# Edge loop of the GAT kernel: window-index loads on TensorE and VectorE, order of the z matmuls and the logit transpose, and VectorE's waits on its own results

A Trainium2 kernel in raw Bass, reviewed for correctness before it was run.

## The reference

~~~python
import numpy as np
import jax
import jax.numpy as jnp
def _softmax(x, axis=-1):
    return jax.nn.softmax(x, axis=axis)
def _gelu(x):
    return jax.nn.gelu(x, approximate=True)
def _silu(x):
    return jax.nn.silu(x)
def _sigmoid(x):
    return jax.nn.sigmoid(x)
def _layernorm(x, axis=-1, eps=1e-05):
    m = jnp.mean(x, axis=axis, keepdims=True)
    v = jnp.var(x, axis=axis, keepdims=True)
    return (x - m) / jnp.sqrt(v + eps)
def _scatter_add(tgt, idx, src, axis=0):
    return tgt.at[idx].add(src)
def _segment_sum(src, seg, n):
    return jax.ops.segment_sum(src, seg, n)
kernel_name = 'mk_gnn_preln_d1_gnn_r8_a548f8'
def setup_inputs(seed: int=0):
    np.random.seed(seed)
    _w = jnp.asarray
    def _rec_inputs():
        import jax
        import jax.numpy as jnp
        _gk = jax.random.key(seed)
        x = -0.0002117 + 1 * jax.random.normal(jax.random.fold_in(_gk, 1), (6250, 256), jnp.float32)
        _s = jax.random.randint(jax.random.fold_in(_gk, 2), (100000,), 0, 6250, jnp.int32)
        _d = jax.random.randint(jax.random.fold_in(_gk, 3), (100000,), 0, 6250, jnp.int32)
        _loop = jnp.arange(6250, dtype=jnp.int32)
        src = jnp.concatenate([_s, _d, _loop])
        dst = jnp.concatenate([_d, _s, _loop])
        _o = jnp.argsort(dst, stable=True)
        src = src[_o]
        dst = dst[_o]
        edge_attr_32 = jax.random.uniform(jax.random.fold_in(_gk, 12), (206250, 32), jnp.float32, 0.0, 1)
        return (x, src, dst, edge_attr_32)
    x, src, dst, edge_attr_32 = _rec_inputs()
    def _L0_gnn_setup():
        import jax, jax.numpy as jnp
        import numpy as np
        N = 12500
        E = 200000
        D_NODE = 256
        D_MSG = 128
        D_RBF = 32
        H = 8
        D_HEAD = D_MSG // H
        key = jax.random.key(seed)
        ks = jax.random.split(key, 12)
        x = jax.random.normal(ks[0], (N, D_NODE), dtype=jnp.float32)
        rbf = jax.random.uniform(ks[1], (E, D_RBF), dtype=jnp.float32)
        dst = jax.random.randint(ks[2], (E,), 0, N)
        r = jax.random.randint(ks[3], (E,), 1, N)
        src = (dst + r) % N
        edge_index = jnp.stack([src, dst]).astype(jnp.int64)
        batch = jnp.zeros((N,), dtype=jnp.int64)
        s = 0.05
        W_n2m = jax.random.normal(ks[4], (D_MSG, D_NODE), dtype=jnp.float32) * s
        W_r2m = jax.random.normal(ks[5], (D_MSG, D_RBF), dtype=jnp.float32) * s
        Wl = jax.random.normal(ks[6], (D_MSG, D_MSG), dtype=jnp.float32) * s
        bl = jnp.zeros((D_MSG,), dtype=jnp.float32)
        Wr = jax.random.normal(ks[7], (D_MSG, D_MSG), dtype=jnp.float32) * s
        br = jnp.zeros((D_MSG,), dtype=jnp.float32)
        We = jax.random.normal(ks[8], (D_MSG, D_MSG), dtype=jnp.float32) * s
        att = jax.random.normal(ks[9], (H, D_HEAD), dtype=jnp.float32) * s
        bias = jnp.zeros((D_MSG,), dtype=jnp.float32)
        W_m2n = jax.random.normal(ks[10], (D_NODE, D_MSG), dtype=jnp.float32) * s
        return {'x': x, 'rbf': rbf, 'edge_index': edge_index, 'batch': batch, 'W_n2m': W_n2m, 'W_r2m': W_r2m, 'Wl': Wl, 'bl': bl, 'Wr': Wr, 'br': br, 'We': We, 'att': att, 'bias': bias, 'W_m2n': W_m2n}
    _L0_gnn_all = _L0_gnn_setup()
    _L0_gnn_in = {k: v for k, v in _L0_gnn_all.items() if k in ('W_n2m', 'W_r2m', 'Wl', 'bl', 'Wr', 'br', 'We', 'att', 'bias', 'W_m2n')}
    del _L0_gnn_all
    return {'x': x, 'src': src, 'dst': dst, 'edge_attr_32': edge_attr_32, 'L0_gnn_W_n2m': _L0_gnn_in['W_n2m'], 'L0_gnn_W_r2m': _L0_gnn_in['W_r2m'], 'L0_gnn_Wl': _L0_gnn_in['Wl'], 'L0_gnn_bl': _L0_gnn_in['bl'], 'L0_gnn_Wr': _L0_gnn_in['Wr'], 'L0_gnn_br': _L0_gnn_in['br'], 'L0_gnn_We': _L0_gnn_in['We'], 'L0_gnn_att': _L0_gnn_in['att'], 'L0_gnn_bias': _L0_gnn_in['bias'], 'L0_gnn_W_m2n': _L0_gnn_in['W_m2n']}
def reference(x, src, dst, edge_attr_32, L0_gnn_W_n2m, L0_gnn_W_r2m, L0_gnn_Wl, L0_gnn_bl, L0_gnn_Wr, L0_gnn_br, L0_gnn_We, L0_gnn_att, L0_gnn_bias, L0_gnn_W_m2n):
    import jax
    import jax.numpy as jnp
    def _L0_gnn_ref(x, rbf, edge_index, batch, W_n2m, W_r2m, Wl, bl, Wr, br, We, att, bias, W_m2n):
        import jax, jax.numpy as jnp
        import numpy as np
        N = 12500
        E = 200000
        D_NODE = 256
        D_MSG = 128
        D_RBF = 32
        H = 8
        D_HEAD = D_MSG // H
        n = x.shape[0]
        h, d = att.shape
        xm = x @ W_n2m.T
        ea = rbf @ W_r2m.T
        src, dst = (edge_index[0], edge_index[1])
        deg = jax.ops.segment_sum(jnp.ones((ea.shape[0],), ea.dtype), dst, num_segments=n)
        loop_attr = jax.ops.segment_sum(ea, dst, num_segments=n) / jnp.maximum(deg, 1.0)[:, None]
        loop_idx = jnp.arange(n, dtype=src.dtype)
        src_f = jnp.concatenate([src, loop_idx])
        dst_f = jnp.concatenate([dst, loop_idx])
        ea_f = jnp.concatenate([ea, loop_attr], axis=0)
        xl = (xm @ Wl.T + bl).reshape(n, h, d)
        xr = (xm @ Wr.T + br).reshape(n, h, d)
        e = (ea_f @ We.T).reshape(-1, h, d)
        u = jax.nn.leaky_relu(xl[src_f] + xr[dst_f] + e, 0.2)
        logits = jnp.einsum('ehd,hd->eh', u, att)
        mx = jax.ops.segment_max(logits, dst_f, num_segments=n)
        p = jnp.exp(logits - mx[dst_f])
        denom = jax.ops.segment_sum(p, dst_f, num_segments=n)
        alpha = p / denom[dst_f]
        msg = xl[src_f] * alpha[:, :, None]
        out = jax.ops.segment_sum(msg, dst_f, num_segments=n).reshape(n, h * d) + bias
        return out @ W_m2n.T
    edge_index = jnp.stack([src, dst])
    batch0 = jnp.zeros((6250,), jnp.int32)
    h = jnp.maximum(_layernorm(x, axis=-1), 0.0)
    x = x + _L0_gnn_ref(h, edge_attr_32, edge_index, batch0, L0_gnn_W_n2m, L0_gnn_W_r2m, L0_gnn_Wl, L0_gnn_bl, L0_gnn_Wr, L0_gnn_br, L0_gnn_We, L0_gnn_att, L0_gnn_bias, L0_gnn_W_m2n)
    return x
_drawn_inputs = setup_inputs
def setup_inputs(seed=0):
    import zlib
    import numpy as np
    out = dict(_drawn_inputs(seed))
    spreads = {'L0_gnn_bl': (0.0, 0.1), 'L0_gnn_br': (0.0, 0.8), 'L0_gnn_bias': (0.0, 0.1)}
    factors = {'edge_attr_32': 8.0,
     'L0_gnn_W_r2m': 8.0,
     'L0_gnn_Wr': 8.0,
     'L0_gnn_We': 8.0,
     'L0_gnn_att': 8.0}
    for name, (base, spread) in spreads.items():
        noise = np.random.default_rng([zlib.crc32(name.encode()), seed]).standard_normal(out[name].shape)
        drawn = base * np.exp(spread * noise) if base else spread * noise
        out[name] = jnp.asarray(drawn.astype(out[name].dtype))
    for name, factor in factors.items():
        out[name] = (out[name] * factor).astype(out[name].dtype)
    return out
~~~

## The kernel before

This version passed the check below.

Parts that the change does not touch are left out, as marked.

~~~python
from contextlib import ExitStack
import numpy as np
import concourse.bass as bass
from concourse import mybir
FP32, BF16, I32 = mybir.dt.float32, mybir.dt.bfloat16, mybir.dt.int32
ALU, ACT, AX = mybir.AluOpType, mybir.ActivationFunctionType, mybir.AxisListType
P = 128
N, D_NODE, D_MSG, D_RBF, HEADS = 6250, 256, 128, 32, 8
D_HEAD = D_MSG // HEADS
E = 206250
TILES = 4
GROUP = TILES * P
GROUPS = -(-E // GROUP)
OVERLAP = GROUPS * GROUP - E
WINDOWS = -(-N // P)
LAST_ROWS = N - (WINDOWS - 1) * P
STEPS = GROUPS + WINDOWS - 1
CHUNKS = -(-GROUPS // P)
ROW = D_MSG + HEADS
PARTS = 3
HC = D_HEAD + 1
MSG = HEADS * HC
CNT = MSG + 1
AGG = CNT + D_RBF
MAXIMA = TILES * HEADS
FILLED = 72
BIG = 2.0 ** 100
NO_NODE = 1 << 20
X_LIMIT = 60.0
EPS = 1e-5
SLOPE = 0.2
RING = 8
UNROLL = 8
META = 3 * TILES
XCHUNKS = 6
WRING = 4
FB = 7
FBATCH = WINDOWS // FB
# ... lines 39 to 48 left out
def inside(j, count):
    return not isinstance(j, int) or 0 <= j < count
def one(k):
    return slice(k, k + 1) if isinstance(k, int) else bass.DynSlice(k, 1)
def parts_of(parts, w, i):
    return parts[:, one(w), i].rearrange("p a d -> p (a d)")
def settled(eng, value):
    return value if isinstance(value, int) else eng.snap(eng.to_reg(value))
def high(words):
    return words.bitcast(BF16).rearrange("p (c two) -> p c two", two=2)[:, :, 1]
def at(tile, w):
    if isinstance(w, int):
        return tile[:, w]
    return tile[:, bass.DynSlice(w, 1), :].rearrange("p a d -> p (a d)")
def gat_kernel(nc, x, src, dst, edge_attr, W_n2m, W_r2m, Wl, bl, Wr, br, We, att, bias, W_m2n, out):
    xl_table = nc.dram_tensor("xl_table", (WINDOWS * P, ROW), FP32, kind="Internal").ap()
    xr_table = nc.dram_tensor("xr_table", (WINDOWS * P, ROW), FP32, kind="Internal").ap()
    meta_dram = nc.dram_tensor("meta_dram", (GROUPS, P, META), I32, kind="Internal").ap()
    starts_dram = nc.dram_tensor("starts_dram", (GROUPS, TILES, P), FP32, kind="Internal").ap()
    with ExitStack() as ctx:
        def sb(name, shape, dt=FP32):
            return ctx.enter_context(nc.sbuf_tensor(name, shape, dt))
# ... lines 71 to 82 left out
        banks = ctx.enter_context(nc.psum_tensor("banks", [P, 8, 512], FP32))
# ... lines 84 to 94 left out
def prologue(nc, banks, xl_table, meta_dram, starts_dram, inputs,
# ... lines 96 to 101 left out
    with ExitStack() as ctx:
        def sb(name, shape, dt=FP32):
            return ctx.enter_context(nc.sbuf_tensor(name, shape, dt))
        def sem(name):
            return ctx.enter_context(nc.semaphore(name))
# ... lines 107 to 194 left out
        def _(pool):
            nc.gpsimd.memset(ones[:], 1.0).then_inc(ones_ready, 1)
            nc.gpsimd.memset(ident[:], 0.0).then_inc(ident_zero, 1)
            nc.gpsimd.memset(x_sb[:, full_w, :], 0.0).then_inc(x_tail_zero, 1)
            nc.gpsimd.memset(masked[:], NO_NODE).then_inc(mask_ready, 1)
# ... lines 200 to 206 left out
            pool.wait_ge(ident_ready, 1)
            nc.gpsimd.tensor_copy(ident16[:], ident[:]).then_inc(ident16_ready, 1)
        @block.scalar
        def _(act):
# ... lines 211 to 240 left out
            for w, s, _ in sweep(act, -2, WRING, WINDOWS - 2, WINDOWS + 2, WRING):
                if inside(w + 2, WINDOWS):
                    if inside(w, WINDOWS):
                        act.wait_ge(hT_done, w + 1)
                    nc.scalar.activation(h[:, s % 2], at(x_sb, w + 2), ACT.Relu, bias=shift[:, one(w + 2)],
                                         scale=rstd[:, one(w + 2)]).then_inc(h_ready, 1)
                if inside(w - 1, WINDOWS):
                    act.wait_ge(lr_ready, w)
# ... lines 249 to 255 left out
        def _(pe):
# ... lines 257 to 259 left out
            for i in range(3):
                nc.tensor.transpose(wps[0][:, i * P:(i + 1) * P], Wlre[:, i], ident[:]).then_inc(wT_done, 1)
            for i in range(2):
                nc.tensor.transpose(wps[1][:, i * P:(i + 1) * P], Wout[:, i], ident[:]).then_inc(wT_done, 1)
            pe.wait_ge(lasts_ready, 1)
            nc.tensor.matmul(cps[0:WINDOWS, 0:GROUPS], ones[0:1, 0:WINDOWS], lasts[:], start=True, stop=True
# ... lines 266 to 282 left out
            for w, s, _ in sweep(pe, -1, WRING, WINDOWS - 2, WINDOWS, WRING):
                if inside(w + 1, WINDOWS):
# ... lines 285 to 288 left out
                    nc.tensor.transpose(hT_ps[n][:, 0:P], h[:, n, 0:P], ident[:])
                    nc.tensor.transpose(hT_ps[n][:, P:2 * P], h[:, n, P:2 * P], ident[:]).then_inc(hT_done, 1)
                if inside(w, WINDOWS):
                    pe.wait_ge(hT_ready, w + 1)
# ... lines 293 to 299 left out
        def _(dve):
            dve.wait_ge(groups_in, 16 * (2 * CHUNKS + 3))
            for c in range(CHUNKS):
# ... lines 303 to 317 left out
                nc.vector.tensor_scalar(starts_b[0:r, c % 2, :, 1:P].rearrange("g t p -> g p t"), e[:, 0:P - 1, :],
                                        -BIG, None, ALU.mult).then_inc(starts_ready, 1)
                dve.wait_ge(starts_ready, c + 1)
                nc.vector.tensor_scalar(e[:, 0:P - 1, :], e[:, 0:P - 1, :], BIG, None, ALU.mult).then_inc(flags_ready, 1)
            for w in range(WINDOWS):
                if w % xc == 0:
# ... lines 324 to 330 left out
            dve.wait_ge(mv_done, WINDOWS)
            nc.vector.tensor_scalar(var_eps[:], mv[:, :, 1], EPS, None, ALU.add).then_inc(var_done, 1)
            dve.wait_ge(iotas_int, 3)
            nc.vector.tensor_copy(iota_n[:], iota_ni[:]).then_inc(iotas_ready, 1)
            nc.vector.tensor_copy(iota_s[:], iota_si[:]).then_inc(iotas_ready, 1)
            nc.vector.tensor_copy(iota_w[:], iota_wi[:]).then_inc(iotas_ready, 1)
            dve.wait_ge(iotas_ready, 3)
            nc.vector.tensor_scalar(bound_w[:], iota_w[:], float(P), None, ALU.mult).then_inc(iotas_ready, 1)
            dve.wait_ge(lasts_in, 32)
            nc.vector.tensor_copy(lasts[:], lasts_i[:]).then_inc(lasts_ready, 1)
# ... lines 341 to 343 left out
            nc.vector.scalar_tensor_tensor(out=shift[:], in0=mv[:, :, 0], scalar=-1.0, in1=rstd[:],
                                           op0=ALU.mult, op1=ALU.mult).then_inc(shift_done, 1)
            dve.wait_ge(wT_done, 5)
            nc.vector.tensor_copy(WlreT[:].rearrange("p i d -> p (i d)"), wps[0][:, 0:3 * P]).then_inc(wT_ready, 1)
# ... lines 348 to 361 left out
            nc.vector.tensor_tensor(Watt[:], Wall[:, :, 0:D_MSG], att_bc[:].unsqueeze(1).broadcast_to([P, 7, D_MSG]),
                                    ALU.mult).then_inc(w_att, 1)
            dve.wait_ge(w_att, 1)
            nc.vector.tensor_reduce(Wshare[:], Watt[:].rearrange("p b (h d) -> p b h d", h=HEADS), AX.X, ALU.add
                                    ).then_inc(w_sum, 1)
            dve.wait_ge(w_sum, 1)
            nc.vector.tensor_scalar(Wall[:, :, D_MSG:ROW], Wshare[:], SLOPE, None, ALU.mult).then_inc(w_share, 1)
            dve.wait_ge(w_share, 1)
            for t in range(TILES):
# ... lines 371 to 378 left out
            dve.wait_ge(counted, 2)
            nc.vector.tensor_scalar(first[:], count[:], float(GROUPS - 1), None, ALU.min).then_inc(clipped, 1)
            dve.wait_ge(clipped, 1)
            nc.vector.tensor_tensor(first_step[:], first[:], iota_w[0:WINDOWS], ALU.add).then_inc(first_ready, 1)
            dve.wait_ge(first_ready, 1)
            nc.vector.tensor_scalar(begun[:], iota_s[:], first_step[:], None, ALU.is_ge).then_inc(begun_ready, 1)
            dve.wait_ge(walk_spread, 1)
            nc.vector.tensor_scalar(base_tab[:], cps[:, 0:STEPS], -1.0, float(P), ALU.add, ALU.mult).then_inc(tabs_ready, 1)
            nc.vector.tensor_scalar(walk[0:1, 0], cps[0:1, 0:STEPS], -1.0, None, ALU.add).then_inc(walk_done, 1)
            dve.wait_ge(walk_done, 1)
            nc.vector.tensor_copy(win_tab[:], walk[0:1, 0]).then_inc(tabs_ready, 1)
            nc.vector.tensor_tensor(walk[0:1, 1], iota_s[0:1, :], walk[0:1, 0], ALU.subtract).then_inc(grp_done, 1)
            dve.wait_ge(grp_done, 1)
            nc.vector.tensor_copy(grp_tab[:], walk[0:1, 1]).then_inc(tabs_ready, 1)
# ... lines 393 to 397 left out
            for w, s, r in sweep(dve, -1, WRING, WINDOWS - 2, WINDOWS + 2, WRING):
# ... lines 399 to 410 left out
                if inside(w - 1, WINDOWS):
                    dve.wait_ge(hi_ready, w)
                    nc.vector.tensor_tensor(rest[:, (s - 1) % WRING], lr_sb[:, (s - 1) % WRING, ROW:],
                                            parts_of(xr_parts, w - 1, 0), ALU.subtract).then_inc(rest_ready, 1)
                if inside(w - 2, WINDOWS):
                    dve.wait_ge(mid_ready, w - 1)
                    nc.vector.tensor_tensor(parts_of(xr_parts, w - 2, 2), rest[:, (s - 2) % WRING],
                                            parts_of(xr_parts, w - 2, 1), ALU.subtract).then_inc(lo_ready, 1)
def edge_loop(nc, banks, xl_table, meta_dram, starts_dram, edge_attr,
              xr_parts, ident, ident16, iota_n, att_relu, Wc_diag, base_tab, win_tab, grp_tab, edge_tab,
              acc, node_max):
    with ExitStack() as ctx:
        def sb(name, shape, dt=FP32):
            return ctx.enter_context(nc.sbuf_tensor(name, shape, dt))
        def sem(name):
            return ctx.enter_context(nc.semaphore(name))
# ... lines 427 to 452 left out
        msg = sb("msg", [P, 2, TILES, AGG])
        z_ps = banks[:, 0:2].rearrange("p b (t d) -> p (b t) d", t=2)
        ohT_ps = banks[:, 2, 0:GROUP // 2].bitcast(BF16)
        rbfT_ps = banks[:, 2, GROUP // 2:GROUP // 2 + P]
        LT_all, LT_ps = banks[0:FILLED, 3, 0:P], banks[0:MAXIMA, 3, 0:P]
        FT_all, FT_ps = banks[:, 4, 0:FILLED], banks[:, 4, 0:MAXIMA].rearrange("p (t h) -> p t h", h=HEADS)
        ext_all, ext_ps = banks[:, 5, 0:MAXIMA], banks[:, 5, 0:MAXIMA].rearrange("p (t h) -> p t h", h=HEADS)
        M_ps = banks[:, 6, 0:MAXIMA].rearrange("p (t h) -> p t h", h=HEADS)
        U_ps = banks[:, 7, 0:AGG]
        loads = [sem(f"loads{i}") for i in range(RING)]
        gathers = [sem(f"gathers{i}") for i in range(RING)]
        FULL, GATHERED = 3 * 16, TILES * 16
        state_ready, ones_set = sem("state_ready"), sem("ones_set")
        (slot_ready, dist_ready, oh_ready, ohT_done, ohT_ready, rbfT_ready, z_done, z_ready, att_done, sum_done,
         logit_ready, LT_done, scan_done, FT_done, last_ready, last_lo_ready, ext_done, step_done, max_ready,
         fall_ready, max_kept, max_lo_ready, M_done, above_done, centred_ready, weight_ready, shrink_ready,
         attr_ready, msg_ready, agg_done, scaled, added) = map(sem, (
             "slot_ready", "dist_ready", "oh_ready", "ohT_done", "ohT_ready", "rbfT_ready", "z_done", "z_ready",
             "att_done", "sum_done", "logit_ready", "LT_done", "scan_done", "FT_done", "last_ready", "last_lo_ready",
             "ext_done", "step_done", "max_ready", "fall_ready", "max_kept", "max_lo_ready", "M_done", "above_done",
             "centred_ready", "weight_ready", "shrink_ready", "attr_ready", "msg_ready", "agg_done", "scaled", "added"))
        block = ctx.enter_context(nc.Block())
        first, last_turn = -3, STEPS + 3
        looped = (RING - 3, STEPS - 3)
        @block.sync
        def _(sp):
            for k, s, _ in sweep(sp, 0, RING, STEPS, STEPS):
                if inside(k - RING, STEPS):
                    sp.wait_ge(agg_done, k - RING + 1)
                g = sp.value_load(grp_tab[0:1, one(k)], min_val=0, max_val=GROUPS - 1)
                e = sp.value_load(edge_tab[0:1, one(k)], min_val=0, max_val=E - GROUP)
                sp.dma_start(meta[:, s], meta_dram[bass.DynSlice(g, 1)].rearrange("g p m -> p (g m)")
                             ).then_inc(loads[s], 16)
                sp.dma_start(rbf[:, s], edge_attr[bass.DynSlice(e, GROUP), :].rearrange("(p t) k -> p (t k)", t=TILES)
                             ).then_inc(loads[s], 16)
                row = starts_dram[bass.DynSlice(g, 1)].rearrange("g t p -> t g p")
                sp.dma_start(starts[:, s], row.broadcast_to([TILES, HEADS, P])).then_inc(loads[s], 16)
        @block.gpsimd
        def _(pool):
            nc.gpsimd.memset(logit_all[:], 1.0).then_inc(state_ready, 1)
            nc.gpsimd.memset(run_all[:], 0.0).then_inc(state_ready, 1)
            nc.gpsimd.memset(minus_big[:], -BIG).then_inc(state_ready, 1)
            for k, s, r in sweep(pool, 0, RING, STEPS, STEPS):
                full = settled(pool, (r + 1) * FULL)
                pool.wait_ge(state_ready, 3)
                pool.wait_ge(loads[s], full)
                for t in range(TILES):
                    pool.indirect_dma_start(out=xl_g[:, s, t], out_offset=None, in_=xl_table,
                                            in_offset=bass.IndirectOffsetOnAxis(ap=meta[:, s, t:t + 1], axis=0)
                                            ).then_inc(gathers[s], 16)
        @block.tensor
        def _(pe):
            for k, s, r in sweep(pe, first, *looped, last_turn):
                if inside(k + 1, STEPS):
                    w = pe.value_load(win_tab[0:1, one(k + 1)], min_val=0, max_val=WINDOWS - 1)
                if inside(k - 3, STEPS):
                    pe.wait_ge(msg_ready, k - 2)
                    pe.wait_ge(attr_ready, k - 2)
                    if inside(k - 4, STEPS):
                        pe.wait_ge(added, k - 3)
                    for t in range(TILES):
                        mm = nc.tensor.matmul(U_ps, onehot[:, (s - 3) % RING, t], msg[:, (s - 3) % 2, t],
                                              start=t == 0, stop=t == TILES - 1)
                    mm.then_inc(agg_done, 1)
                if inside(k - 1, STEPS):
                    pe.wait_ge(scan_done, k)
                    nc.tensor.transpose(FT_all, run_all[:], ident[0:FILLED, 0:FILLED]).then_inc(FT_done, 1)
                if inside(k - 2, STEPS):
                    pe.wait_ge(max_lo_ready, k - 1)
                    for t in range(TILES):
                        to_edges = onehotT[:, (s - 2) % 4, t * P:(t + 1) * P]
                        nc.tensor.matmul(M_ps[:, t], to_edges, high(new_max[:]), start=True, stop=False)
                        mm = nc.tensor.matmul(M_ps[:, t], to_edges, max_lo[:], start=False, stop=True)
                    mm.then_inc(M_done, 1)
                if inside(k + 1, STEPS):
                    pe.wait_ge(rbfT_ready, k + 2)
                    if inside(k, STEPS):
                        pe.wait_ge(z_ready, k + 1)
                    for t in range(0, TILES, 2):
                        nc.tensor.matmul(z_ps[:, t:t + 2, 0:ROW], rbfT[:, (s + 1) % 2],
                                         Wc_diag[:, t * ROW:(t + 2) * ROW], start=True, stop=False)
                if inside(k + 2, STEPS):
                    pe.wait_ge(oh_ready, k + 3)
                    if inside(k + 1, STEPS):
                        pe.wait_ge(rbfT_ready, k + 2)
                    for t in range(TILES):
                        nc.tensor.transpose(ohT_ps[:, t * P:(t + 1) * P], high(onehot[:, (s + 2) % RING, t]), ident16[:])
                    nc.tensor.transpose(rbfT_ps, rbf[:, (s + 2) % RING], ident[:]).then_inc(ohT_done, 1)
                if inside(k - 1, STEPS):
                    pe.wait_ge(last_lo_ready, k)
                    nc.tensor.matmul(ext_all, ident16[:], minus_big[:], start=True, stop=False)
                    for t in range(TILES):
                        to_nodes = high(onehot[:, (s - 1) % RING, t])
                        flag = high(meta[:, (s - 1) % RING, 2 * TILES + t:2 * TILES + t + 1])
                        nc.tensor.matmul(ext_ps[:, t], to_nodes, flag.broadcast_to([P, HEADS]), start=False, stop=False)
                        nc.tensor.matmul(ext_ps[:, t], to_nodes, high(last_max[:, t]), start=False, stop=False)
                        mm = nc.tensor.matmul(ext_ps[:, t], to_nodes, last_lo[:, t], start=False, stop=t == TILES - 1)
                    mm.then_inc(ext_done, 1)
                if inside(k, STEPS):
                    full = settled(pe, k + 1)
                    pe.wait_ge(state_ready, 3)
                    pe.wait_ge(logit_ready, full)
                    nc.tensor.transpose(LT_all, logit_all[:, s % 2], ident[:]).then_inc(LT_done, 1)
                if inside(k + 1, STEPS):
                    pe.wait_ge(ohT_ready, k + 2)
                    for t in range(TILES):
                        for part in range(PARTS):
                            mm = nc.tensor.matmul(z_ps[:, t, 0:ROW], onehotT[:, (s + 1) % 4, t * P:(t + 1) * P],
                                                  parts_of(xr_parts, w, part),
                                                  start=False, stop=t % 2 == 1 and part == PARTS - 1)
                    mm.then_inc(z_done, 1)
        @block.scalar
        def _(act):
            for k, s, r in sweep(act, first, *looped, last_turn):
                if inside(k + 3, STEPS):
                    s3, r3 = (s + 3) % RING, r + (s + 3) // RING
                    act.wait_ge(loads[s3], (r3 + 1) * FULL)
                    nc.scalar.activation(minus_slot[:], meta[:, s3, TILES:2 * TILES].bitcast(FP32), ACT.Identity,
                                         scale=-1.0, bias=base_tab[:, one(k + 3)]).then_inc(slot_ready, 1)
                if inside(k - 2, STEPS):
                    if inside(k - 4, STEPS):
                        act.wait_ge(agg_done, k - 3)
                    nc.scalar.activation(msg[:, s % 2, :, CNT:AGG],
                                         rbf[:, (s - 2) % RING].rearrange("p (t k) -> p t k", t=TILES), ACT.Copy
                                         ).then_inc(attr_ready, 1)
                if inside(k + 3, STEPS):
                    act.wait_ge(slot_ready, k + 4)
                    for t in range(TILES):
                        nc.scalar.activation(distance[:, t], iota_n[:], ACT.Abs, bias=minus_slot[:, t:t + 1]
                                             ).then_inc(dist_ready, 1)
                if inside(k - 2, STEPS):
                    act.wait_ge(fall_ready, k - 1)
                    nc.scalar.activation(shrink[:, s % 2], fall[:, s % 2], ACT.Exp).then_inc(shrink_ready, 1)
                if inside(k + 3, STEPS):
                    act.wait_ge(dist_ready, (k + 4) * TILES)
                    nc.scalar.activation(onehot[:, (s + 3) % RING], distance[:], ACT.Relu, scale=-1.0, bias=1.0
                                         ).then_inc(oh_ready, 1)
                if inside(k - 2, STEPS):
                    act.wait_ge(centred_ready, k - 1)
                    nc.scalar.activation(msg[:, s % 2, :, 0:MSG].rearrange("p t (h c) -> p t h c", c=HC)[:, :, :, D_HEAD],
                                         centred[:], ACT.Exp).then_inc(weight_ready, 1)
                if inside(k + 2, STEPS):
                    act.wait_ge(ohT_done, k + 3)
                    nc.scalar.activation(onehotT[:, (s + 2) % 4], ohT_ps, ACT.Copy).then_inc(ohT_ready, 1)
                    nc.scalar.activation(rbfT[:, s % 2], rbfT_ps, ACT.Copy).then_inc(rbfT_ready, 1)
        @block.vector
        def _(dve):
            nc.vector.memset(acc[:], 0.0).then_inc(scaled, 1)
            nc.vector.memset(node_max[:], -BIG).then_inc(max_kept, 1)
            nc.vector.memset(msg[:, :, :, MSG:CNT], 1.0).then_inc(ones_set, 1)
            dve.wait_ge(state_ready, 3)
            dve.wait_ge(ones_set, 1)
            for k, s, r in sweep(dve, first, *looped, last_turn):
                if inside(k - 2, STEPS):
                    w = dve.value_load(win_tab[0:1, one(k - 2)], min_val=0, max_val=WINDOWS - 1)
                if inside(k, STEPS):
                    dve.wait_ge(z_done, k + 1)
                    dve.wait_ge(gathers[s], (r + 1) * GATHERED)
                    nc.vector.tensor_tensor(z[:, s % 2], z_ps[:, :, 0:ROW], xl_g[:, s], ALU.add).then_inc(z_ready, 1)
                if inside(k - 2, STEPS):
                    dve.wait_ge(max_ready, k - 1)
                    nc.vector.tensor_tensor(max_lo[:], new_max[:], high(new_max[:]), ALU.subtract
                                            ).then_inc(max_lo_ready, 1)
                    nc.vector.tensor_tensor(fall[:, s % 2], at(node_max, w), new_max[:], ALU.subtract
                                            ).then_inc(fall_ready, 1)
                if inside(k - 1, STEPS):
                    dve.wait_ge(LT_done, k)
                    nc.vector.tensor_tensor_scan(run_max, starts[:, (s - 1) % RING], LT_ps, -BIG, ALU.add, ALU.max
                                                 ).then_inc(scan_done, 1)
                if inside(k - 2, STEPS):
                    dve.wait_ge(fall_ready, k - 1)
                    nc.vector.tensor_scalar(at(node_max, w), new_max[:], 1.0, None, ALU.mult).then_inc(max_kept, 1)
                if inside(k, STEPS):
                    dve.wait_ge(z_ready, k + 1)
                    nc.vector.scalar_tensor_tensor(out=u_att[:], in0=z[:, s % 2, :, 0:D_MSG], scalar=0.0,
                                                   in1=att_relu[:].unsqueeze(1).broadcast_to([P, TILES, D_MSG]),
                                                   op0=ALU.max, op1=ALU.mult).then_inc(att_done, 1)
                if inside(k - 1, STEPS):
                    dve.wait_ge(FT_done, k)
                    flags = meta[:, (s - 1) % RING, 2 * TILES:META].bitcast(FP32)
                    nc.vector.scalar_tensor_tensor(out=last_max[:], in0=flags.unsqueeze(2).broadcast_to([P, TILES, HEADS]),
                                                   scalar=1.0 / BIG, in1=FT_ps, op0=ALU.mult, op1=ALU.mult
                                                   ).then_inc(last_ready, 1)
                if inside(k - 2, STEPS):
                    dve.wait_ge(M_done, k - 1)
                    nc.vector.tensor_tensor(above[:], logit[s % 2], M_ps, ALU.subtract).then_inc(above_done, 1)
                if inside(k - 1, STEPS):
                    dve.wait_ge(last_ready, k)
                    nc.vector.tensor_tensor(last_lo[:], last_max[:], high(last_max[:].rearrange("p t h -> p (t h)")
                                            ).rearrange("p (t h) -> p t h", h=HEADS), ALU.subtract
                                            ).then_inc(last_lo_ready, 1)
                if inside(k - 2, STEPS):
                    dve.wait_ge(above_done, k - 1)
                    nc.vector.tensor_scalar(centred[:], above[:], X_LIMIT, None, ALU.min).then_inc(centred_ready, 1)
                if inside(k, STEPS):
                    dve.wait_ge(att_done, k + 1)
                    nc.vector.tensor_reduce(u_sum[:], u_att[:].rearrange("p t (h d) -> p t h d", d=D_HEAD),
                                            AX.X, ALU.add).then_inc(sum_done, 1)
                if inside(k - 1, STEPS):
                    w_max = dve.value_load(win_tab[0:1, one(k - 1)], min_val=0, max_val=WINDOWS - 1)
                if inside(k - 3, STEPS):
                    w_sum = dve.value_load(win_tab[0:1, one(k - 3)], min_val=0, max_val=WINDOWS - 1)
                    dve.wait_ge(shrink_ready, k - 2)
                    if inside(k - 4, STEPS):
                        dve.wait_ge(added, k - 3)
                    a = acc[:, one(w_sum), 0:MSG].rearrange("p a (h c) -> p (a h) c", c=HC)
                    nc.vector.tensor_tensor(a, a, shrink[:, (s - 3) % 2].unsqueeze(2).broadcast_to([P, HEADS, HC]),
                                            ALU.mult).then_inc(scaled, 1)
                if inside(k, STEPS):
                    dve.wait_ge(sum_done, k + 1)
                    nc.vector.tensor_tensor(logit[s % 2], u_sum[:], z[:, s % 2, :, D_MSG:ROW], ALU.add
                                            ).then_inc(logit_ready, 1)
                if inside(k - 1, STEPS):
                    dve.wait_ge(ext_done, k)
                    nc.vector.tensor_reduce(step_max[:], ext_ps.rearrange("p t h -> p h t"), AX.X, ALU.max
                                            ).then_inc(step_done, 1)
                if inside(k - 2, STEPS):
                    dve.wait_ge(weight_ready, k - 1)
                    m = msg[:, s % 2, :, 0:MSG].rearrange("p t (h c) -> p t h c", c=HC)
                    nc.vector.tensor_tensor(m[:, :, :, 0:D_HEAD],
                                            xl_g[:, (s - 2) % RING, :, 0:D_MSG].rearrange("p t (h d) -> p t h d", d=D_HEAD),
                                            m[:, :, :, D_HEAD:HC].broadcast_to([P, TILES, HEADS, D_HEAD]), ALU.mult
                                            ).then_inc(msg_ready, 1)
                if inside(k - 1, STEPS):
                    dve.wait_ge(step_done, k)
                    dve.wait_ge(max_kept, k)
                    nc.vector.tensor_tensor(new_max[:], step_max[:], at(node_max, w_max), ALU.max).then_inc(max_ready, 1)
                if inside(k - 3, STEPS):
                    dve.wait_ge(agg_done, k - 2)
                    dve.wait_ge(scaled, k - 1)
                    nc.vector.tensor_tensor(at(acc, w_sum), at(acc, w_sum), U_ps, ALU.add).then_inc(added, 1)
def finale(nc, banks, x, xl_table, xr_table, ident, att_relu, Wc_diag, W_outT, bias_col, acc, node_max, out):
    with ExitStack() as ctx:
        def sb(name, shape, dt=FP32):
            return ctx.enter_context(nc.sbuf_tensor(name, shape, dt))
        def sem(name):
            return ctx.enter_context(nc.semaphore(name))
        x_in = sb("x_in", [P, 2, FB, D_NODE])
        xl_in = sb("xl_in", [P, 2, FB, ROW])
        xr_in = sb("xr_in", [P, 2, FB, ROW])
        deg = sb("deg", [P, FB])
        inv_deg = sb("inv_deg", [P, FB])
        mean = sb("mean", [P, FB, D_RBF])
        meanT = sb("meanT", [D_RBF, FB, P])
        u_att = sb("u_att_loop", [P, FB, D_MSG])
        u_sum = sb("u_sum_loop", [P, FB, HEADS])
        loop_logit = sb("loop_logit", [P, FB, HEADS])
        top = sb("top", [P, FB, HEADS])
        falls = sb("falls", [P, 2, FB, HEADS])
        weights = sb("weights", [P, 2, FB, HEADS])
        old = sb("old", [P, FB, D_MSG])
# ... lines 704 to 721 left out
        T_ps = banks[:, 0:2].rearrange("p b (w d) -> p (b w) d", d=P)
        z_ps = banks[:, 2:6].rearrange("p b (w d) -> p (b w) d", d=256)
        y_ps = banks[:, 6:8].rearrange("p b (w d) -> p (b w) d", d=D_NODE)
        halves = ((0, 4), (4, FB))
        LOADED = 3 * 16
# ... lines 727 to 759 left out
        def _(pe):
            for b, s, r in sweep(pe, *turns):
                n, n_s = b + 1, (s + 1) % 2
                n_r = r + (s + 1) // 2
                if inside(n, FBATCH):
# ... lines 765 to 767 left out
                    for i in range(FB):
                        mm = nc.tensor.transpose(T_ps[0:D_RBF, i], mean[:, i], ident[:])
                    mm.then_inc(meanT_done, 1)
                    pe.wait_ge(loaded[n_s], (n_r + 1) * LOADED)
                    if inside(b, FBATCH):
                        pe.wait_ge(logit_done, n)
                    pe.wait_ge(meanT_ready, n + 1)
                    for i in range(FB):
                        nc.tensor.matmul(z_ps[:, i, 0:ROW], ident[:], xl_in[:, n_s, i], start=True, stop=False)
                        nc.tensor.matmul(z_ps[:, i, 0:ROW], ident[:], xr_in[:, n_s, i], start=False, stop=False)
                        mm = nc.tensor.matmul(z_ps[:, i, 0:ROW], meanT[:, i], Wc_diag[0:D_RBF, 0:ROW],
                                              start=False, stop=True)
                    mm.then_inc(z_done, 1)
                if inside(b, FBATCH):
                    pe.wait_ge(gat_done, b + 1)
                    if isinstance(b, int) and b == FBATCH - 1:
                        pe.wait_ge(tail_loaded, 16)
                    for i in range(FB):
                        mm = nc.tensor.transpose(T_ps[:, i], gat[:, i], ident[:])
                    mm.then_inc(gatT_done, 1)
                    pe.wait_ge(gatT_ready, b + 1)
                    for half, (lo, hi) in enumerate(halves):
                        if half or inside(b - 1, FBATCH):
                            pe.wait_ge(result_ready, b * 2 + half)
                        for i in range(lo, hi):
                            nc.tensor.matmul(y_ps[:, i - lo], gatT[:, i], W_outT[:], start=True, stop=False)
                            mm = nc.tensor.matmul(y_ps[:, i - lo], ident[:], x_in[:, s, i], start=False, stop=True)
                        mm.then_inc(y_done, 1)
        @block.scalar
        def _(act):
            for b, s, r in sweep(act, *turns):
# ... lines 799 to 808 left out
                if inside(b, FBATCH):
                    if inside(b - 2, FBATCH):
                        act.wait_ge(written[s], r * 16)
                    for half, (lo, hi) in enumerate(halves):
                        act.wait_ge(y_done, b * 2 + half + 1)
                        nc.scalar.activation(result[:, s, lo:hi], y_ps[:, 0:hi - lo], ACT.Copy
                                             ).then_inc(result_ready, 1)
        @block.vector
        def _(dve):
# ... lines 818 to 821 left out
            for b, s, r in sweep(dve, *turns):
                n, n_s = b + 1, (s + 1) % 2
                if inside(n, FBATCH):
                    a = span(acc, n)
                    if inside(b, FBATCH):
                        dve.wait_ge(meanT_done, n)
                    nc.vector.tensor_scalar(deg[:], a[:, :, MSG], 1.0, None, ALU.max).then_inc(deg_done, 1)
                    dve.wait_ge(deg_done, n + 1)
                    nc.vector.reciprocal(inv_deg[:], deg[:]).then_inc(inv_done, 1)
# ... lines 831 to 834 left out
                if inside(b, FBATCH):
# ... lines 836 to 843 left out
                    nc.vector.tensor_tensor(heads(own[:]), heads(xl_in[:, s, :, 0:D_MSG]), spread(weights[:, 1]),
                                            ALU.mult).then_inc(own_done, 1)
                    dve.wait_ge(total_done, b + 1)
                    nc.vector.reciprocal(inv_total[:], total[:]).then_inc(itotal_done, 1)
# ... lines 848 to 856 left out
                if inside(n, FBATCH):
                    dve.wait_ge(z_done, n + 1)
                    nc.vector.scalar_tensor_tensor(out=u_att[:], in0=z_ps[:, 0:FB, 0:D_MSG], scalar=0.0,
                                                   in1=att_relu[:].unsqueeze(1).broadcast_to([P, FB, D_MSG]),
                                                   op0=ALU.max, op1=ALU.mult).then_inc(att_done, 1)
                    dve.wait_ge(att_done, n + 1)
                    nc.vector.tensor_reduce(u_sum[:], heads(u_att[:]), AX.X, ALU.add).then_inc(sum_done, 1)
# ... lines 864 to 866 left out
                    dve.wait_ge(logit_done, n + 1)
                    nc.vector.tensor_tensor(top[:], loop_logit[:], span(node_max, n), ALU.max).then_inc(top_done, 1)
                    dve.wait_ge(top_done, n + 1)
                    nc.vector.tensor_tensor(falls[:, 0], span(node_max, n), top[:], ALU.subtract
                                            ).then_inc(falls_done, 1)
                    nc.vector.tensor_tensor(falls[:, 1], loop_logit[:], top[:], ALU.subtract).then_inc(falls_done, 1)
_INS = ["x", "src", "dst", "edge_attr_32"] + ["L0_gnn_" + n for n in (
    "W_n2m", "W_r2m", "Wl", "bl", "Wr", "br", "We", "att", "bias", "W_m2n")]
def kernel(**inputs):
# ... lines 876 to 879 left out
    for name in _INS:
        a = np.ascontiguousarray(inputs[name])
        arrays[f"in_{name}"] = a
        args.append(nc.dram_tensor(f"in_{name}", a.shape, mybir.dt.from_np(a.dtype), kind="ExternalInput").ap())
    args.append(nc.dram_tensor("out_0", (N, D_NODE), FP32, kind="ExternalOutput").ap())
# ... lines 885 to 887 left out
~~~

## The change

The change shortens the critical path of the software-pipelined edge loop. In most loop turns VectorE loads only one window index and keeps it in a `window` dict for the later turns that need it, and TensorE's own index load moves closer to its use. The z accumulation is split into two halves, so that half of it runs before TensorE waits for the logits and issues their transpose. Three VectorE waits on its own earlier results are dropped, because waits on later VectorE instructions already order those accesses.

~~~diff
--- before.py
+++ after.py
@@ -502,10 +502,8 @@
                                             ).then_inc(gathers[s], 16)
         @block.tensor
         def _(pe):
             for k, s, r in sweep(pe, first, *looped, last_turn):
-                if inside(k + 1, STEPS):
-                    w = pe.value_load(win_tab[0:1, one(k + 1)], min_val=0, max_val=WINDOWS - 1)
                 if inside(k - 3, STEPS):
                     pe.wait_ge(msg_ready, k - 2)
                     pe.wait_ge(attr_ready, k - 2)
                     if inside(k - 4, STEPS):
@@ -530,8 +528,10 @@
                         pe.wait_ge(z_ready, k + 1)
                     for t in range(0, TILES, 2):
                         nc.tensor.matmul(z_ps[:, t:t + 2, 0:ROW], rbfT[:, (s + 1) % 2],
                                          Wc_diag[:, t * ROW:(t + 2) * ROW], start=True, stop=False)
+                if inside(k + 1, STEPS):
+                    w = pe.value_load(win_tab[0:1, one(k + 1)], min_val=0, max_val=WINDOWS - 1)
                 if inside(k + 2, STEPS):
                     pe.wait_ge(oh_ready, k + 3)
                     if inside(k + 1, STEPS):
                         pe.wait_ge(rbfT_ready, k + 2)
@@ -547,20 +547,23 @@
                         nc.tensor.matmul(ext_ps[:, t], to_nodes, flag.broadcast_to([P, HEADS]), start=False, stop=False)
                         nc.tensor.matmul(ext_ps[:, t], to_nodes, high(last_max[:, t]), start=False, stop=False)
                         mm = nc.tensor.matmul(ext_ps[:, t], to_nodes, last_lo[:, t], start=False, stop=t == TILES - 1)
                     mm.then_inc(ext_done, 1)
-                if inside(k, STEPS):
-                    full = settled(pe, k + 1)
-                    pe.wait_ge(state_ready, 3)
-                    pe.wait_ge(logit_ready, full)
-                    nc.tensor.transpose(LT_all, logit_all[:, s % 2], ident[:]).then_inc(LT_done, 1)
                 if inside(k + 1, STEPS):
                     pe.wait_ge(ohT_ready, k + 2)
-                    for t in range(TILES):
-                        for part in range(PARTS):
-                            mm = nc.tensor.matmul(z_ps[:, t, 0:ROW], onehotT[:, (s + 1) % 4, t * P:(t + 1) * P],
-                                                  parts_of(xr_parts, w, part),
-                                                  start=False, stop=t % 2 == 1 and part == PARTS - 1)
+                for half in (0, 1):
+                    if inside(k + 1, STEPS):
+                        for t in (2 * half, 2 * half + 1):
+                            for part in range(PARTS):
+                                mm = nc.tensor.matmul(z_ps[:, t, 0:ROW], onehotT[:, (s + 1) % 4, t * P:(t + 1) * P],
+                                                      parts_of(xr_parts, w, part),
+                                                      start=False, stop=t % 2 == 1 and part == PARTS - 1)
+                    if half == 0 and inside(k, STEPS):
+                        full = settled(pe, k + 1)
+                        pe.wait_ge(state_ready, 3)
+                        pe.wait_ge(logit_ready, full)
+                        nc.tensor.transpose(LT_all, logit_all[:, s % 2], ident[:]).then_inc(LT_done, 1)
+                if inside(k + 1, STEPS):
                     mm.then_inc(z_done, 1)
         @block.scalar
         def _(act):
             for k, s, r in sweep(act, first, *looped, last_turn):
@@ -601,28 +604,31 @@
             nc.vector.memset(node_max[:], -BIG).then_inc(max_kept, 1)
             nc.vector.memset(msg[:, :, :, MSG:CNT], 1.0).then_inc(ones_set, 1)
             dve.wait_ge(state_ready, 3)
             dve.wait_ge(ones_set, 1)
+            window = {}
             for k, s, r in sweep(dve, first, *looped, last_turn):
-                if inside(k - 2, STEPS):
-                    w = dve.value_load(win_tab[0:1, one(k - 2)], min_val=0, max_val=WINDOWS - 1)
+                for back in (3, 2) if isinstance(k, int) or s == looped[0] % RING else ():
+                    if inside(k - back, STEPS):
+                        window[(s - back) % RING] = dve.value_load(win_tab[0:1, one(k - back)], min_val=0, max_val=WINDOWS - 1)
                 if inside(k, STEPS):
                     dve.wait_ge(z_done, k + 1)
                     dve.wait_ge(gathers[s], (r + 1) * GATHERED)
                     nc.vector.tensor_tensor(z[:, s % 2], z_ps[:, :, 0:ROW], xl_g[:, s], ALU.add).then_inc(z_ready, 1)
                 if inside(k - 2, STEPS):
                     dve.wait_ge(max_ready, k - 1)
                     nc.vector.tensor_tensor(max_lo[:], new_max[:], high(new_max[:]), ALU.subtract
                                             ).then_inc(max_lo_ready, 1)
-                    nc.vector.tensor_tensor(fall[:, s % 2], at(node_max, w), new_max[:], ALU.subtract
+                    w_max = window[(s - 2) % RING]
+                    nc.vector.tensor_tensor(fall[:, s % 2], at(node_max, w_max), new_max[:], ALU.subtract
                                             ).then_inc(fall_ready, 1)
                 if inside(k - 1, STEPS):
                     dve.wait_ge(LT_done, k)
                     nc.vector.tensor_tensor_scan(run_max, starts[:, (s - 1) % RING], LT_ps, -BIG, ALU.add, ALU.max
                                                  ).then_inc(scan_done, 1)
                 if inside(k - 2, STEPS):
                     dve.wait_ge(fall_ready, k - 1)
-                    nc.vector.tensor_scalar(at(node_max, w), new_max[:], 1.0, None, ALU.mult).then_inc(max_kept, 1)
+                    nc.vector.tensor_scalar(at(node_max, w_max), new_max[:], 1.0, None, ALU.mult).then_inc(max_kept, 1)
                 if inside(k, STEPS):
                     dve.wait_ge(z_ready, k + 1)
                     nc.vector.scalar_tensor_tensor(out=u_att[:], in0=z[:, s % 2, :, 0:D_MSG], scalar=0.0,
                                                    in1=att_relu[:].unsqueeze(1).broadcast_to([P, TILES, D_MSG]),
@@ -648,14 +654,12 @@
                     dve.wait_ge(att_done, k + 1)
                     nc.vector.tensor_reduce(u_sum[:], u_att[:].rearrange("p t (h d) -> p t h d", d=D_HEAD),
                                             AX.X, ALU.add).then_inc(sum_done, 1)
                 if inside(k - 1, STEPS):
-                    w_max = dve.value_load(win_tab[0:1, one(k - 1)], min_val=0, max_val=WINDOWS - 1)
+                    window[(s - 1) % RING] = dve.value_load(win_tab[0:1, one(k - 1)], min_val=0, max_val=WINDOWS - 1)
                 if inside(k - 3, STEPS):
-                    w_sum = dve.value_load(win_tab[0:1, one(k - 3)], min_val=0, max_val=WINDOWS - 1)
+                    w_sum = window[(s - 3) % RING]
                     dve.wait_ge(shrink_ready, k - 2)
-                    if inside(k - 4, STEPS):
-                        dve.wait_ge(added, k - 3)
                     a = acc[:, one(w_sum), 0:MSG].rearrange("p a (h c) -> p (a h) c", c=HC)
                     nc.vector.tensor_tensor(a, a, shrink[:, (s - 3) % 2].unsqueeze(2).broadcast_to([P, HEADS, HC]),
                                             ALU.mult).then_inc(scaled, 1)
                 if inside(k, STEPS):
@@ -674,13 +678,11 @@
                                             m[:, :, :, D_HEAD:HC].broadcast_to([P, TILES, HEADS, D_HEAD]), ALU.mult
                                             ).then_inc(msg_ready, 1)
                 if inside(k - 1, STEPS):
                     dve.wait_ge(step_done, k)
-                    dve.wait_ge(max_kept, k)
-                    nc.vector.tensor_tensor(new_max[:], step_max[:], at(node_max, w_max), ALU.max).then_inc(max_ready, 1)
+                    nc.vector.tensor_tensor(new_max[:], step_max[:], at(node_max, window[(s - 1) % RING]), ALU.max).then_inc(max_ready, 1)
                 if inside(k - 3, STEPS):
                     dve.wait_ge(agg_done, k - 2)
-                    dve.wait_ge(scaled, k - 1)
                     nc.vector.tensor_tensor(at(acc, w_sum), at(acc, w_sum), U_ps, ALU.add).then_inc(added, 1)
 def finale(nc, banks, x, xl_table, xr_table, ident, att_relu, Wc_diag, W_outT, bias_col, acc, node_max, out):
     with ExitStack() as ctx:
         def sb(name, shape, dt=FP32):
~~~

## The check

The check is the build for the chip, then a run in the instruction-level simulator with its race detector on. The run must end, and the outputs must be finite and agree with the reference within bounds. The ways it can end:

A. it passes
B. a data race: two accesses to the same memory (SBUF, PSUM or DRAM) that nothing orders, a PSUM bank conflict among them
C. a semaphore race: a wait that different increments can meet, or an increment or clear that is not ordered with a wait and can change what the wait sees
D. deadlock or hang: instructions wait on each other for ever, whether the build finds the cycle, the simulator stops, or the run times out
E. NaN or inf turns up in an output or on the way
F. wrong values: finite, but they differ from the reference by more than the check allows
G. a read of memory that was never written or still holds another tile's data, or an access out of bounds
H. the build refuses the kernel: no space, an operand or instruction that the hardware rules do not allow, or a check of the builder such as low-precision accumulation
I. the chip stops the program with an error

## The review, before the run

Sizes: GROUPS = 403, WINDOWS = 49 and STEPS = 451. Turns run from -3 to 453. The hardware loop covers 5 to 444, which is 440 turns, so a few integer turns remain after it.

**Dropped VectorE waits.** The old code waits on its own results almost everywhere, even for a write after a read (`dve.wait_ge(fall_ready, k - 1)` before `node_max` is rewritten). Same-engine order is therefore not taken for granted. The Trainium skill's page "VectorE: DVE Perf Modes" says the pipeline drain does not make a same-engine read-after-write safe. A wait on a later VectorE instruction should cover earlier ones. The old code relies on this when it waits only on `ones_set` before the first scaling of `acc`. Each removed wait therefore needs such a cover in every turn.

- `max_kept, k` before `new_max`: `step_max` is issued after the `node_max` write and `dve.wait_ge(step_done, k)` remains. Both sit under `inside(k - 1, STEPS)`, so the cover holds in every turn.
- `added, k - 3` before the scaling of `acc`: the previous turn's `added` must be complete.
  - Up to turn 450, `z` is issued later and `dve.wait_ge(z_ready, k + 1)` covers it.
  - In turns 451 and 452, `fall` and its `fall_ready` wait cover it.
  - In turn 453 only `inside(k - 3, STEPS)` is true. The turn holds `wait_ge(shrink_ready, 451)`, the scaling, `wait_ge(agg_done, 451)` and the add. `shrink_ready` comes from ScalarE after `fall_ready`, in turn 452, ahead of that turn's `added`. Nothing orders the add of turn 452 before the scaling of turn 453.
- `scaled, k - 1` before the add into `acc`:
  - Through turn 451, `step_max` is issued after the scaling and `step_done` is waited on.
  - In turn 452, k - 1 = 451 is outside, so `step_max` and its wait are gone. The remaining waits are `weight_ready` and `agg_done`. `weight_ready` follows `centred`, issued before the scaling. `agg_done >= 450` follows `msg_ready` and `added` from turn 451. Neither implies that the scaling of turn 452 finished.
  - In turn 453, `agg_done >= 451` depends on `msg_ready` and `added` of turn 452, again before this turn's scaling.

The bytes overlap for certain within a turn. The scaling writes `acc[:, one(w_sum), 0:MSG]`, and `at(acc, w_sum)` reads and writes the same window with the same `w_sum`. In turn 453 the two are adjacent VectorE instructions with no wait that covers the first. The add of turn 452 and the scaling of turn 453 also share a window whenever steps 449 and 450 do, which is expected since the last window spans about seven groups. This epilogue deserves the least trust.

**`window` dict.** The loop starts at slot 5. There, `s == looped[0] % RING` loads slots 2 and 3, and each turn then loads slot s - 1. Turn s = 6 uses slots 3, 4 and 5, all loaded in that body, and the later turns follow the same pattern. Integer turns load backs 3 and 2 again, so no value from the previous trip is needed. `w_max` and `w_sum` name the right steps. Safe.

**TensorE order.** `w` is still loaded before the z matmuls. `ohT_ready >= k + 2` comes from ScalarE turn k - 1, which needs only TensorE work up to turn k - 1. `logit_ready >= k + 1` needs this turn's FT and M results, both issued earlier. No cycle.

**PSUM.** Half 0 accumulates in bank 0 (t = 0, 1), the transpose writes bank 3, and half 1 finishes bank 1. The starting matmuls still wait for `z_ready`. The start and stop flags are unchanged, and each bank opens once. `LT_ps` is rewritten only after `logit_ready`, which follows the scan that read it.

**Counts.** `z_done` still gets one increment per step, on the last matmul of half 1. At k = 450 only the transpose runs and `mm` is not touched. The increments of `scaled`, `max_kept` and `added` are unchanged, and TensorE keeps its `added` wait before it rewrites `U_ps`.

**Numerics.** The arithmetic and its order are the same. If the tail executes in order, the values agree with the reference.

Chances: A 12, B 80, C 1, D 2, E 0.5, F 2, G 0.5, H 1.5, I 0.5.

Forecast: B

## The result

The version failed with a data race.

~~~text
RaceCondition: Single-core race (core 0)
READ(acc) without proper synchronization with prior op WRITE(acc) which is DVE instruction #8023, but this READ is only synchronized with DVE instructions through #8022.
Prior Instruction I-5608 : DVE TensorTensor out=[dt.float32@acc_set:R[DVE_tmp_5613][[8281, 128], [1, 136]]] in=[dt.float32@acc_set:R[DVE_tmp_5613][[8281, 128], [1, 136]], dt.float32@shrink_set+8:[[16, 128], [1, 8], [0, 17]]] op=AluOpType.mult  update:S[scaled]++1
Current Instruction I-5618 : DVE TensorTensor wait:S[agg_done]>=450 out=[dt.float32@acc_set:R[DVE_tmp_5613][[8281, 128], [1, 169]]] in=[dt.float32@acc_set:R[DVE_tmp_5613][[8281, 128], [1, 169]], dt.float32@banks_set+3584:[[4096, 128], [1, 169]]] op=AluOpType.add  update:S[added]++1
~~~

## The repair

A later version passed the same check. Against the failing version:

~~~diff
--- before.py
+++ after.py
@@ -653,42 +653,45 @@
                 if inside(k, STEPS):
                     dve.wait_ge(att_done, k + 1)
                     nc.vector.tensor_reduce(u_sum[:], u_att[:].rearrange("p t (h d) -> p t h d", d=D_HEAD),
                                             AX.X, ALU.add).then_inc(sum_done, 1)
                 if inside(k - 1, STEPS):
                     window[(s - 1) % RING] = dve.value_load(win_tab[0:1, one(k - 1)], min_val=0, max_val=WINDOWS - 1)
                 if inside(k - 3, STEPS):
                     w_sum = window[(s - 3) % RING]
                     dve.wait_ge(shrink_ready, k - 2)
+                    if not inside(k - 1, STEPS):
+                        dve.wait_ge(added, k - 3)
                     a = acc[:, one(w_sum), 0:MSG].rearrange("p a (h c) -> p (a h) c", c=HC)
                     nc.vector.tensor_tensor(a, a, shrink[:, (s - 3) % 2].unsqueeze(2).broadcast_to([P, HEADS, HC]),
                                             ALU.mult).then_inc(scaled, 1)
                 if inside(k, STEPS):
                     dve.wait_ge(sum_done, k + 1)
                     nc.vector.tensor_tensor(logit[s % 2], u_sum[:], z[:, s % 2, :, D_MSG:ROW], ALU.add
                                             ).then_inc(logit_ready, 1)
                 if inside(k - 1, STEPS):
                     dve.wait_ge(ext_done, k)
                     nc.vector.tensor_reduce(step_max[:], ext_ps.rearrange("p t h -> p h t"), AX.X, ALU.max
                                             ).then_inc(step_done, 1)
+                if inside(k - 3, STEPS):
+                    dve.wait_ge(scaled, k - 1)
+                    dve.wait_ge(agg_done, k - 2)
+                    nc.vector.tensor_tensor(at(acc, w_sum), at(acc, w_sum), U_ps, ALU.add).then_inc(added, 1)
                 if inside(k - 2, STEPS):
                     dve.wait_ge(weight_ready, k - 1)
                     m = msg[:, s % 2, :, 0:MSG].rearrange("p t (h c) -> p t h c", c=HC)
                     nc.vector.tensor_tensor(m[:, :, :, 0:D_HEAD],
                                             xl_g[:, (s - 2) % RING, :, 0:D_MSG].rearrange("p t (h d) -> p t h d", d=D_HEAD),
                                             m[:, :, :, D_HEAD:HC].broadcast_to([P, TILES, HEADS, D_HEAD]), ALU.mult
                                             ).then_inc(msg_ready, 1)
                 if inside(k - 1, STEPS):
                     dve.wait_ge(step_done, k)
                     nc.vector.tensor_tensor(new_max[:], step_max[:], at(node_max, window[(s - 1) % RING]), ALU.max).then_inc(max_ready, 1)
-                if inside(k - 3, STEPS):
-                    dve.wait_ge(agg_done, k - 2)
-                    nc.vector.tensor_tensor(at(acc, w_sum), at(acc, w_sum), U_ps, ALU.add).then_inc(added, 1)
 def finale(nc, banks, x, xl_table, xr_table, ident, att_relu, Wc_diag, W_outT, bias_col, acc, node_max, out):
     with ExitStack() as ctx:
         def sb(name, shape, dt=FP32):
             return ctx.enter_context(nc.sbuf_tensor(name, shape, dt))
         def sem(name):
             return ctx.enter_context(nc.semaphore(name))
         x_in = sb("x_in", [P, 2, FB, D_NODE])
         xl_in = sb("xl_in", [P, 2, FB, ROW])
         xr_in = sb("xr_in", [P, 2, FB, ROW])
~~~

## Which parts matter

Each of these was run through the same check:

- only the part of the repair at lines 662 to 662 (from `a = acc[:, one(w_sum), 0:MSG].rearrange("p a (h c) -> p (a h) c", c=HC`) of the failing version: failed with a data race, as before
- only the part of the repair at lines 673 to 673 (from `if inside(k - 2, STEPS):`) of the failing version: failed with a data race, as before
- only the part of the repair at lines 683 to 685 (from `if inside(k - 3, STEPS):`) of the failing version: deadlocked ("DeadlockException: Deadlock detected! / simulate(): machine quiescent with 47 timeline(s) still parked — deadlock: /   core 0 I-1929: parked on SemWait { wait: SyncWait { sync_type: semaphore, id: 165, ant_name: Some("loads1"), wait_mode: sem_ge_reg, wait_value: None, wait_reg: Some("Pool_Pool_tmp_1906_snap_1924") }, receive_overhead_ns: 8 }")
- the repair without its part at lines 662 to 662 (from `a = acc[:, one(w_sum), 0:MSG].rearrange("p a (h c) -> p (a h) c", c=HC`) of the failing version: failed with a data race, as before
- the repair without its part at lines 673 to 673 (from `if inside(k - 2, STEPS):`) of the failing version: deadlocked ("DeadlockException: Deadlock detected! / simulate(): machine quiescent with 47 timeline(s) still parked — deadlock: /   core 0 I-1929: parked on SemWait { wait: SyncWait { sync_type: semaphore, id: 165, ant_name: Some("loads1"), wait_mode: sem_ge_reg, wait_value: None, wait_reg: Some("Pool_Pool_tmp_1906_snap_1924") }, receive_overhead_ns: 8 }")
- the repair without its part at lines 683 to 685 (from `if inside(k - 3, STEPS):`) of the failing version: failed with a data race, as before

## Why

The failing add waits for `S[agg_done]>=450`. The source line is `dve.wait_ge(agg_done, k - 2)`, so this is turn k = 452 (STEPS = 451). The earlier write is that same turn's scaling of `acc`, whose entry carries `update:S[scaled]++1`. Both instructions address `acc` through the same register, so the bytes overlap.

The change removed `dve.wait_ge(scaled, k - 1)` in front of the add and `dve.wait_ge(added, k - 3)` in front of the scaling. In most turns another wait covers the first loss. `step_max` is issued after the scaling, and `dve.wait_ge(step_done, k)` stands before the add. Both sit under `inside(k - 1, STEPS)`. In turn 451, k - 1 = 450 is still inside. In turn 452 it is 451, so `step_max`, its wait and `new_max` all disappear.

What remains in turn 452, in VectorE order, is `max_lo`, `fall`, the `node_max` copy, `above`, `centred`, the scaling, the message product and the add. Two waits stand between scaling and add.
- `weight_ready >= 451` comes from ScalarE after `centred_ready >= 451`. `centred` is the instruction just before the scaling.
- `agg_done >= 450` comes from TensorE after `msg_ready >= 450` and `added >= 449`, both raised in VectorE's turn 451.

Neither reaches the scaling. This fits "synchronized with DVE instructions through #8022" with the scaling as #8023. That #8022 is `centred` is inferred from the order of the code.

The second lost wait leaves a hole in turn 453. There `inside(k - 2, STEPS)` is false too, so the `fall_ready` wait is gone. `shrink_ready >= 451` was raised after turn 452's `fall` and ahead of its add. Nothing orders the add of turn 452 before the scaling of turn 453.

The repair has three parts.
- The first restores `dve.wait_ge(added, k - 3)` under `if not inside(k - 1, STEPS):`, that is in turns 452 and 453. It closes the hole of turn 453. The repair without it still fails with a data race. That run's message is not printed, but the code leaves this pair open.
- The second inserts the add earlier, headed by `dve.wait_ge(scaled, k - 1)`. That wait closes the reported race. At the new place the wait is needed in every turn, because the add now stands before the `step_done` wait.
- The third deletes the old add.

The second and third parts are two halves of one move. With only the insertion, each step adds twice and increments `added` twice, so those races say little about the `scaled` wait.

With only the deletion nothing increments `added`. TensorE waits for `added >= 1` in turn 4, before the aggregation of step 1. The removed add of turn 3 would have supplied it. `agg_done` therefore stops at 1. The sync engine needs `agg_done >= 2` before its load for k = 9, so the second fill of slot 1 is never issued and GpSimd stays parked on `loads1`, as the tool prints.

The repair cures the fault: each wait names the increment of the instruction that must finish. The `window` dict, TensorE's reordering and the dropped `max_kept` wait remain in the passing version and have nothing to do with it.

The runs do not separate the restored `scaled` wait from the moved add. A smaller repair that the code supports keeps the add where it was and puts both waits back under `not inside(k - 1, STEPS)` (not run). The original, with both waits in every turn, passed.

## On a chip

It could do harm: the Trainium skill's page "VectorE: DVE Perf Modes" reports stale reads measured between two consecutive Vector instructions with no semaphore, and says one intervening Vector instruction removes them. In turn 452 the message product stands between scaling and add, but in turn 453 no Vector arithmetic stands between them, only the `agg_done` wait, which may delay the add but does not follow the scaling. Between the add of turn 452 and the scaling of turn 453 stand only an index load and the `shrink_ready` wait, so part of `acc` could be wrong there; no chip run is shown.

## The review in hindsight

The review named the fault, the turn and the letter. The deciding step was "In turn 452, k - 1 = 451 is outside, so `step_max` and its wait are gone." It did not stop at finding that `step_done` covers the removed `scaled` wait in the steady state. It asked in which turns the covering instruction exists, then traced `weight_ready` and `agg_done` back to the VectorE instructions they imply. The tool's `agg_done>=450` and its cut just before the scaling match that trace.

It also found the second hole, the add of turn 452 against the scaling of turn 453. The printed message does not mention that pair, but the repair without the `added` wait still fails with a data race, as its trace would predict.

It closed the `max_kept` removal with the `step_done` wait under the same guard. The passing version still lacks `max_kept`, which agrees. No real flaw was found.

## What to carry to other kernels

When a same-engine wait is dropped because a later wait covers it, compare the guards of the two. In a software-pipelined loop the covering instruction may belong to another stage and vanish in the last turns. Write out the drain turns one by one, and follow each remaining cross-engine wait back to the last instruction it implies on the engine in question. A semaphore raised by work issued before the write does not order that write.
